# Attention block: first graph layer of one batch interleaved tile by tile with the second layer of the batch before it, on TensorE, ScalarE and VectorE

A Trainium2 kernel in raw Bass, reviewed for correctness before it was run.

## The reference

~~~python
import numpy as np
import jax
import jax.numpy as jnp
def _softmax(x, axis=-1):
    return jax.nn.softmax(x, axis=axis)
def _gelu(x):
    return jax.nn.gelu(x, approximate=True)
def _silu(x):
    return jax.nn.silu(x)
def _sigmoid(x):
    return jax.nn.sigmoid(x)
def _layernorm(x, axis=-1, eps=1e-05):
    m = jnp.mean(x, axis=axis, keepdims=True)
    v = jnp.var(x, axis=axis, keepdims=True)
    return (x - m) / jnp.sqrt(v + eps)
def _scatter_add(tgt, idx, src, axis=0):
    return tgt.at[idx].add(src)
def _segment_sum(src, seg, n):
    return jax.ops.segment_sum(src, seg, n)
kernel_name = 'mk_xattn_ffn_d1_seqx_r4_78718a'
def setup_inputs(seed: int=0):
    np.random.seed(seed)
    _w = jnp.asarray
    def _rec_inputs():
        import jax
        import jax.numpy as jnp
        _rk = jax.random.key(seed)
        x = 0.01048 + 0.1018 * jax.random.normal(jax.random.fold_in(_rk, 1), (4, 512, 512), jnp.float32)
        _lenS = 512 - jax.random.randint(jax.random.fold_in(_rk, 7), (4,), 0, max(1, 512 // 4) + 1, jnp.int32)
        _lenS2 = 512 - jax.random.randint(jax.random.fold_in(_rk, 8), (4,), 0, max(1, 512 // 4) + 1, jnp.int32)
        _ctx_512P = jax.random.normal(jax.random.fold_in(_rk, 11), (4, 16, 128), jnp.float32)
        _ctx_512c = jax.random.dirichlet(jax.random.fold_in(_rk, 511), 0.3 * jnp.ones((16,), jnp.float32), (4, 512))
        _ctx_512t = jnp.einsum('bsk,bkd->bsd', _ctx_512c, _ctx_512P)
        _ctx_512t = _ctx_512t * jax.lax.rsqrt(jnp.mean(jnp.square(_ctx_512t)) + 1e-12) * 0.953939
        ctx_512 = -0.000292821 + 1.00034 * (_ctx_512t + 0.3 * jax.random.normal(jax.random.fold_in(_rk, 611), (4, 512, 128), jnp.float32))
        return (x, ctx_512)
    x, ctx_512 = _rec_inputs()
    def _L0_xattn_setup():
        import jax, jax.numpy as jnp
        import numpy as np
        LRELU_ALPHA = 0.2
        MASK_VAL = -10000000000.0
        B, N, F_IN = (4, 512, 128)
        H, F_OUT = (8, 64)
        F_HID = H * F_OUT
        def gat_layer(x, adj, W, a_self, a_neigh, b):
            feat = jnp.einsum('nf,hfo->hno', x, W)
            attn_self = jnp.einsum('hno,ho->hn', feat, a_self)
            attn_neigh = jnp.einsum('hno,ho->hn', feat, a_neigh)
            e = attn_self[:, :, None] + attn_neigh[:, None, :]
            e = jax.nn.leaky_relu(e, LRELU_ALPHA)
            e = e + MASK_VAL * (1.0 - adj)[None, :, :]
            alpha = jax.nn.softmax(e, axis=-1)
            out = jnp.einsum('hnm,hmo->hno', alpha, feat) + b[:, None, :]
            out = jnp.transpose(out, (1, 0, 2)).reshape(out.shape[1], -1)
            return jax.nn.elu(out)
        key = jax.random.key(seed)
        ks = jax.random.split(key, 10)
        feats = jax.random.normal(ks[0], (B, N, F_IN), dtype=jnp.float32)
        a = (jax.random.uniform(ks[1], (B, N, N)) < 0.01).astype(jnp.float32)
        adj = jnp.maximum(a, jnp.eye(N, dtype=jnp.float32)[None])
        s0 = 1.0 / np.sqrt(F_IN)
        s1 = 1.0 / np.sqrt(F_HID)
        return {'feats': feats, 'adj': adj, 'W0': jax.random.normal(ks[2], (H, F_IN, F_OUT), dtype=jnp.float32) * s0, 'a_self0': jax.random.normal(ks[3], (H, F_OUT), dtype=jnp.float32) * 0.1, 'a_neigh0': jax.random.normal(ks[4], (H, F_OUT), dtype=jnp.float32) * 0.1, 'b0': jnp.zeros((H, F_OUT), dtype=jnp.float32), 'W1': jax.random.normal(ks[5], (H, F_HID, F_OUT), dtype=jnp.float32) * s1, 'a_self1': jax.random.normal(ks[6], (H, F_OUT), dtype=jnp.float32) * 0.1, 'a_neigh1': jax.random.normal(ks[7], (H, F_OUT), dtype=jnp.float32) * 0.1, 'b1': jnp.zeros((H, F_OUT), dtype=jnp.float32)}
    _L0_xattn_all = _L0_xattn_setup()
    _L0_xattn_in = {k: v for k, v in _L0_xattn_all.items() if k in ('W0', 'a_self0', 'a_neigh0', 'b0', 'W1', 'a_self1', 'a_neigh1', 'b1')}
    del _L0_xattn_all
    def _L0_ffn_setup():
        import jax, jax.numpy as jnp
        import numpy as np
        E = 64
        K = 6
        CAP = 128
        SCALE = 1.0
        H = 512
        I = 192
        SI = I * 2
        B, S = (2, 256)
        def _moe(x, gate_w, gate_up_proj, down_proj, shared_gate_w, shared_up_w, shared_down_w):
            b, s, h = x.shape
            T = b * s
            xf = x.reshape(T, h)
            scores = jax.nn.softmax(xf @ gate_w.T, axis=-1)
            topk_w, topk_idx = jax.lax.top_k(scores, K)
            topk_w = topk_w * SCALE
            flat_e = topk_idx.reshape(-1)
            order = jnp.argsort(flat_e)
            sorted_e = flat_e[order]
            sorted_tok = (order // K).astype(jnp.int32)
            sorted_w = topk_w.reshape(-1)[order]
            counts = jnp.zeros((E,), jnp.int32).at[flat_e].add(1)
            offsets = jnp.cumsum(counts) - counts
            pos = jnp.arange(T * K, dtype=jnp.int32) - offsets[sorted_e]
            buf_tok = jnp.full((E, CAP), T, jnp.int32).at[sorted_e, pos].set(sorted_tok, mode='drop')
            buf_w = jnp.zeros((E, CAP), x.dtype).at[sorted_e, pos].set(sorted_w, mode='drop')
            xp = jnp.concatenate([xf, jnp.zeros((1, h), x.dtype)], axis=0)
            gx = xp[buf_tok]
            gu = jnp.einsum('ech,ehi->eci', gx, gate_up_proj)
            g, u = jnp.split(gu, 2, axis=-1)
            hid = jax.nn.silu(g) * u
            eo = jnp.einsum('eci,eih->ech', hid, down_proj) * buf_w[..., None]
            routed = jnp.zeros((T + 1, h), x.dtype).at[buf_tok.reshape(-1)].add(eo.reshape(-1, h))[:T]
            shared = jax.nn.silu(xf @ shared_gate_w.T) * (xf @ shared_up_w.T) @ shared_down_w.T
            return (routed + shared).reshape(b, s, h)
        key = jax.random.key(seed)
        ks = jax.random.split(key, 7)
        x = jax.random.normal(ks[0], (B, S, H), jnp.float32)
        gate_w = jax.random.normal(ks[1], (E, H), jnp.float32) * 0.02
        gate_up_proj = jax.random.normal(ks[2], (E, H, 2 * I), jnp.float32) * 0.02
        down_proj = jax.random.normal(ks[3], (E, I, H), jnp.float32) * 0.02
        shared_gate_w = jax.random.normal(ks[4], (SI, H), jnp.float32) * 0.02
        shared_up_w = jax.random.normal(ks[5], (SI, H), jnp.float32) * 0.02
        shared_down_w = jax.random.normal(ks[6], (H, SI), jnp.float32) * 0.02
        return dict(x=x, gate_w=gate_w, gate_up_proj=gate_up_proj, down_proj=down_proj, shared_gate_w=shared_gate_w, shared_up_w=shared_up_w, shared_down_w=shared_down_w)
    _L0_ffn_all = _L0_ffn_setup()
    _L0_ffn_in = {k: v for k, v in _L0_ffn_all.items() if k in ('gate_w', 'gate_up_proj', 'down_proj', 'shared_gate_w', 'shared_up_w', 'shared_down_w')}
    del _L0_ffn_all
    return {'x': x, 'ctx_512': ctx_512, 'L0_xattn_W0': _L0_xattn_in['W0'], 'L0_xattn_a_self0': _L0_xattn_in['a_self0'], 'L0_xattn_a_neigh0': _L0_xattn_in['a_neigh0'], 'L0_xattn_b0': _L0_xattn_in['b0'], 'L0_xattn_W1': _L0_xattn_in['W1'], 'L0_xattn_a_self1': _L0_xattn_in['a_self1'], 'L0_xattn_a_neigh1': _L0_xattn_in['a_neigh1'], 'L0_xattn_b1': _L0_xattn_in['b1'], 'L0_ffn_gate_w': _L0_ffn_in['gate_w'], 'L0_ffn_gate_up_proj': _L0_ffn_in['gate_up_proj'], 'L0_ffn_down_proj': _L0_ffn_in['down_proj'], 'L0_ffn_shared_gate_w': _L0_ffn_in['shared_gate_w'], 'L0_ffn_shared_up_w': _L0_ffn_in['shared_up_w'], 'L0_ffn_shared_down_w': _L0_ffn_in['shared_down_w']}
def reference(x, ctx_512, L0_xattn_W0, L0_xattn_a_self0, L0_xattn_a_neigh0, L0_xattn_b0, L0_xattn_W1, L0_xattn_a_self1, L0_xattn_a_neigh1, L0_xattn_b1, L0_ffn_gate_w, L0_ffn_gate_up_proj, L0_ffn_down_proj, L0_ffn_shared_gate_w, L0_ffn_shared_up_w, L0_ffn_shared_down_w):
    import jax
    import jax.numpy as jnp
    def _L0_xattn_ref(feats, adj, W0, a_self0, a_neigh0, b0, W1, a_self1, a_neigh1, b1):
        import jax, jax.numpy as jnp
        import numpy as np
        LRELU_ALPHA = 0.2
        MASK_VAL = -10000000000.0
        B, N, F_IN = (4, 512, 128)
        H, F_OUT = (8, 64)
        F_HID = H * F_OUT
        def gat_layer(x, adj, W, a_self, a_neigh, b):
            feat = jnp.einsum('nf,hfo->hno', x, W)
            attn_self = jnp.einsum('hno,ho->hn', feat, a_self)
            attn_neigh = jnp.einsum('hno,ho->hn', feat, a_neigh)
            e = attn_self[:, :, None] + attn_neigh[:, None, :]
            e = jax.nn.leaky_relu(e, LRELU_ALPHA)
            e = e + MASK_VAL * (1.0 - adj)[None, :, :]
            alpha = jax.nn.softmax(e, axis=-1)
            out = jnp.einsum('hnm,hmo->hno', alpha, feat) + b[:, None, :]
            out = jnp.transpose(out, (1, 0, 2)).reshape(out.shape[1], -1)
            return jax.nn.elu(out)
        def per_graph(x, a):
            h = gat_layer(x, a, W0, a_self0, a_neigh0, b0)
            return gat_layer(h, a, W1, a_self1, a_neigh1, b1)
        return jax.vmap(per_graph)(feats, adj)
    def _L0_ffn_ref(x, gate_w, gate_up_proj, down_proj, shared_gate_w, shared_up_w, shared_down_w):
        import jax, jax.numpy as jnp
        import numpy as np
        E = 64
        K = 6
        CAP = 128
        SCALE = 1.0
        H = 512
        I = 192
        SI = I * 2
        B, S = (2, 256)
        def _moe(x, gate_w, gate_up_proj, down_proj, shared_gate_w, shared_up_w, shared_down_w):
            b, s, h = x.shape
            T = b * s
            xf = x.reshape(T, h)
            scores = jax.nn.softmax(xf @ gate_w.T, axis=-1)
            topk_w, topk_idx = jax.lax.top_k(scores, K)
            topk_w = topk_w * SCALE
            flat_e = topk_idx.reshape(-1)
            order = jnp.argsort(flat_e)
            sorted_e = flat_e[order]
            sorted_tok = (order // K).astype(jnp.int32)
            sorted_w = topk_w.reshape(-1)[order]
            counts = jnp.zeros((E,), jnp.int32).at[flat_e].add(1)
            offsets = jnp.cumsum(counts) - counts
            pos = jnp.arange(T * K, dtype=jnp.int32) - offsets[sorted_e]
            buf_tok = jnp.full((E, CAP), T, jnp.int32).at[sorted_e, pos].set(sorted_tok, mode='drop')
            buf_w = jnp.zeros((E, CAP), x.dtype).at[sorted_e, pos].set(sorted_w, mode='drop')
            xp = jnp.concatenate([xf, jnp.zeros((1, h), x.dtype)], axis=0)
            gx = xp[buf_tok]
            gu = jnp.einsum('ech,ehi->eci', gx, gate_up_proj)
            g, u = jnp.split(gu, 2, axis=-1)
            hid = jax.nn.silu(g) * u
            eo = jnp.einsum('eci,eih->ech', hid, down_proj) * buf_w[..., None]
            routed = jnp.zeros((T + 1, h), x.dtype).at[buf_tok.reshape(-1)].add(eo.reshape(-1, h))[:T]
            shared = jax.nn.silu(xf @ shared_gate_w.T) * (xf @ shared_up_w.T) @ shared_down_w.T
            return (routed + shared).reshape(b, s, h)
        return _moe(x, gate_w, gate_up_proj, down_proj, shared_gate_w, shared_up_w, shared_down_w)
    x = x + _L0_xattn_ref(ctx_512, _layernorm(x, axis=-1), L0_xattn_W0, L0_xattn_a_self0, L0_xattn_a_neigh0, L0_xattn_b0, L0_xattn_W1, L0_xattn_a_self1, L0_xattn_a_neigh1, L0_xattn_b1)
    x = x + _L0_ffn_ref(_layernorm(x, axis=-1), L0_ffn_gate_w, L0_ffn_gate_up_proj, L0_ffn_down_proj, L0_ffn_shared_gate_w, L0_ffn_shared_up_w, L0_ffn_shared_down_w)
    return x
_drawn_inputs = setup_inputs
def setup_inputs(seed=0):
    import zlib
    import numpy as np
    out = dict(_drawn_inputs(seed))
    spreads = {'L0_xattn_b0': (0.0, 0.1), 'L0_xattn_b1': (0.0, 0.1)}
    factors = {'L0_ffn_gate_w': 8.0,
     'L0_ffn_gate_up_proj': 8.0,
     'L0_ffn_down_proj': 8.0,
     'L0_ffn_shared_gate_w': 8.0,
     'L0_ffn_shared_up_w': 8.0,
     'L0_ffn_shared_down_w': 8.0}
    for name, (base, spread) in spreads.items():
        noise = np.random.default_rng([zlib.crc32(name.encode()), seed]).standard_normal(out[name].shape)
        drawn = base * np.exp(spread * noise) if base else spread * noise
        out[name] = jnp.asarray(drawn.astype(out[name].dtype))
    for name, factor in factors.items():
        out[name] = (out[name] * factor).astype(out[name].dtype)
    return out
~~~

## The kernel before

This version passed the check below.

Parts that the change does not touch are left out, as marked.

~~~python
from contextlib import ExitStack
import concourse.bass as bass
import concourse.mybir as mybir
F32 = mybir.dt.float32
U32 = mybir.dt.uint32
I32 = mybir.dt.int32
ALU = mybir.AluOpType
ACT = mybir.ActivationFunctionType
AX_X = mybir.AxisListType.X
RMAX = bass.bass_isa.ReduceOp.max
P = 128
B, N, D = 4, 512, 512
FIN, H, O = 128, 8, 64
T = B * N
NT = T // P
TB = N // P
KC = D // P
E, TOPK, CAP = 64, 6, 128
I = 192
IH = I // 2
SI = 2 * I
SC = SI // P
ROW = D + E
EPS = 1e-5
LRELU = 0.2
MASK_VAL = -1e10
U = 4
EXP_FLOOR = -87.336
HALF = T // 2
FORCE_GENERAL = False
def due(value):
    return not (isinstance(value, int) and value <= 0)
def turns(engine, n):
    yield 0
# ... lines 35 to 38 left out
def allocate(nc, ctx, k):
    def sb(name, shape, dt=F32):
        return ctx.enter_context(nc.sbuf_tensor(name, shape, dt))
# ... lines 42 to 53 left out
    k.psum = [ctx.enter_context(nc.psum_tensor(f"bank{i}", [P, 512], F32)) for i in range(8)]
def attention_block(nc, k, a):
    with ExitStack() as ctx:
        def sb(name, shape, dt=F32):
            return ctx.enter_context(nc.sbuf_tensor(name, shape, dt))
        def sem(name):
            return ctx.enter_context(nc.semaphore(name))
        w0 = sb("w0", [P, H * O])
        w1 = sb("w1", [P, KC, H * O])
        absw = sb("absw", [P, KC + 1, H * O])
        b0t = sb("b0t", [P, KC])
        b1bc = sb("b1bc", [P, H * O])
        nodes = sb("nodes", [P, NT, FIN])
# ... lines 67 to 82 left out
        lead = sb("lead", [P, NT])
        ctxT = sb("ctxT", [P, 2, N])
        h1T = sb("h1T", [P, 2, KC, N])
        ex1 = sb("ex1", [P, 2, N])
        re1 = sb("re1", [P, 2, N])
        s2 = sb("s2", [P, 2, H * O])
        ex2 = sb("ex2", [P, 2, H * O])
        re2 = sb("re2", [P, 2, H * O])
        feat = sb("feat", [P, 2, TB, H * O])
        picked = sb("picked", [P, 2, TB, H * O])
# ... lines 93 to 106 left out
        picked_in = [[sem(f"picked_in{j}_{t}") for t in range(TB)] for j in range(2)]
        gT_done, gT_sb = sem("gT_done"), sem("gT_sb")
        l1_done, l1_exp, h1_ready = (sem(s) for s in ("l1_done", "l1_exp", "h1_ready"))
        l2_done, s2_ready, l2_exp, z2_ready, x2_ready = (sem(s) for s in ("l2_done", "s2_ready", "l2_exp", "z2_ready", "x2_ready"))
        absw_done, colsum_done, abs_small, bounds_ready, reduced, rstd_ready, var_ready, rows_ready = (
            sem(s) for s in ("absw_done", "colsum_done", "abs_small", "bounds_ready", "reduced", "rstd_ready", "var_ready", "rows_ready"))
# ... lines 113 to 115 left out
        bank = k.psum
        GT, L1, L2 = bank[0], bank[1:3], bank[3:5]
        CS = bank[5:7]
        WT = bank[1:3]
# ... lines 120 to 128 left out
        with nc.Block() as block:
            @block.sync
            def _(sp):
# ... lines 132 to 137 left out
                load_nodes(0)
                sp.dma_start(w0[:].rearrange("f (h o) -> f h o", h=H),
                             a["W0"].rearrange("h f o -> f h o")).then_inc(w_in, 16)
                sp.dma_start(b0t[:], a["b0"].rearrange("h o -> (h o)").rearrange("(c p) -> p c", p=P),
                             allow_slow_non_contiguous=True).then_inc(w_in, 16)
                load_nodes(1)
                load_x(0)
                for c in range(KC):
                    sp.dma_start(w1[:, c, :].rearrange("f (h o) -> f h o", h=H),
                                 a["W1"][:, c * P:(c + 1) * P, :].rearrange("h f o -> f h o")).then_inc(w1_in, 16)
                sp.dma_start(b1bc[:], a["b1"].rearrange("h o -> (h o)").rearrange("(u d) -> u d", u=1)
# ... lines 149 to 153 left out
                load_nodes(3)
                for j, name in enumerate(("a_self0", "a_neigh0", "a_self1", "a_neigh1", "b0")):
                    sp.dma_start(small[:, j, :], a[name]).then_inc(small_in, 16)
                sp.dma_start(gate_raw[:], a["gate_w"]).then_inc(raw_in, 16)
                sp.dma_start(raw[:, 0:SC, :], a["sh_gate"].rearrange("(s p) d -> p s d", p=P)).then_inc(raw_in, 16)
                sp.dma_start(raw[:, SC:2 * SC, :], a["sh_up"].rearrange("(s p) d -> p s d", p=P)).then_inc(raw_in, 16)
                sp.dma_start(raw_down[:], a["sh_down"].rearrange("(c p) s -> p c s", p=P)).then_inc(raw_in, 16)
                for b in range(B):
                    sp.wait_ge(z2_ready, (b + 1) * TB)
                    sp.dma_start(a[f"feat_dram{b}"].rearrange("(t p) d -> p t d", p=P),
                                 feat[:, b % 2]).then_inc(feat_out[b % 2], 16)
            @block.gpsimd
            def _(pool):
                nc.gpsimd.memset(k.ident[:], 0.0).then_inc(pch, 1)
                pool.wait_ge(pch, 1)
                nc.gpsimd.affine_select(out=k.ident[:], in_=k.ident[:], compare_op=ALU.not_equal, fill=1.0,
                                        base=0, pattern=[[-1, P]], channel_multiplier=1)
                nc.gpsimd.memset(k.ones[:], 1.0)
                nc.gpsimd.memset(k.mhalf[:], -0.5).then_inc(consts, 1)
                nc.gpsimd.iota(iota_ei[:], pattern=[[1, E]], base=0, channel_multiplier=0).then_inc(pch, 1)
                for u in range(2):
                    pool.wait_ge(pch, u + 2)
                    nc.gpsimd.iota(order_i[u * E:(u + 1) * E, :], pattern=[[-2 * P, NT // 2], [-1, P]],
                                   base=3 * T - u * P, channel_multiplier=0).then_inc(pch, 1)
                pool.wait_ge(pch, 4)
                nc.gpsimd.tensor_copy(k.iota_e[:], iota_ei[:])
                nc.gpsimd.tensor_copy(k.order[:], order_i[:])
                def store_node(b):
                    pool.wait_ge(node_ready, b + 1)
                    pool.dma_start(a[f"node_dram{b}"].rearrange("(t p) u -> p (t u)", p=P),
                                   node[:, b * TB:(b + 1) * TB], allow_slow_non_contiguous=True).then_inc(node_stored[b % 2], 16)
                def node_of_node(b):
                    pool.wait_ge(node_stored[b % 2], 16 * (b // 2 + 1))
                    for t in range(b * TB, (b + 1) * TB):
                        pool.indirect_dma_start(
                            node2[:, t:t + 1], None, a[f"node_dram{b}"],
                            bass.IndirectOffsetOnAxis(ap=node[:, t:t + 1], axis=0)).then_inc(node2_in[b % 2], 16)
                def pick(b):
                    pool.wait_ge(node2_in[b % 2], 16 * TB * (b // 2 + 1))
                    pool.wait_ge(feat_out[b % 2], 16 * (b // 2 + 1))
                    if b >= 2:
                        pool.wait_ge(x2_ready, (b - 1) * TB)
                    for t in range(TB):
                        pool.indirect_dma_start(
                            picked[:, b % 2, t, :], None, a[f"feat_dram{b}"],
                            bass.IndirectOffsetOnAxis(ap=node2[:, b * TB + t:b * TB + t + 1], axis=0)).then_inc(picked_in[b % 2][t], 16)
                def add(b):
                    for t in range(TB):
                        n = b * TB + t
                        pool.wait_ge(picked_in[b % 2][t], 16 * (b // 2 + 1))
                        nc.gpsimd.tensor_tensor(k.x[:, n, :], k.x[:, n, :], picked[:, b % 2, t, :], ALU.add).then_inc(x2_ready, 1)
                store_node(0)
                node_of_node(0)
                store_node(1)
                node_of_node(1)
                pick(0)
                add(0)
                store_node(2)
                node_of_node(2)
                pick(1)
                store_node(3)
                add(1)
                node_of_node(3)
                pick(2)
                pool.wait_ge(var_ready, 1)
                nc.gpsimd.tensor_tensor(rstd[:], rstd[:], k.mhalf[:], ALU.pow).then_inc(rstd_ready, 1)
                pool.wait_ge(bounds_ready, 2)
                nc.gpsimd.partition_all_reduce(bounds_max[:, 0:3], bounds[:, 0:3], H, RMAX).then_inc(reduced, 1)
                nc.gpsimd.partition_all_reduce(rowstat_max[:, 0:1], rowstat[:, 0:1], P, RMAX).then_inc(reduced, 1)
                pick(3)
                pool.wait_ge(rows_ready, 1)
                nc.gpsimd.partition_all_reduce(rowstat_max[:, 1:2], rowstat[:, 1:2], P, RMAX).then_inc(reduced, 1)
                pool.wait_ge(var2_ready, B - 1)
                nc.gpsimd.tensor_tensor(k.rstd[:, 0:(B - 1) * TB], k.rstd[:, 0:(B - 1) * TB], k.mhalf[:, 0:(B - 1) * TB], ALU.pow)
            @block.tensor
            def _(pe):
                def first_layer(b):
                    pe.wait_ge(nodes_in[b], 16)
                    if b:
                        pe.wait_ge(gT_sb, b)
                    for t in range(TB):
                        last = nc.tensor.transpose(GT[:, t * P:(t + 1) * P], nodes[:, b * TB + t, :], k.ident[:])
                    last.then_inc(gT_done, 1)
                    pe.wait_ge(gT_sb, b + 1)
                    for c in range(KC):
                        m = b * KC + c
                        if m >= 2:
                            pe.wait_ge(l1_exp, m - 1)
                        nc.tensor.matmul(L1[c % 2][:], w0[:, c * P:(c + 1) * P], ctxT[:, b % 2, :],
                                         start=True, stop=True).then_inc(l1_done, 1)
                def second_layer(b):
                    for t in range(TB):
                        n = b * TB + t
                        if n >= 2:
                            pe.wait_ge(s2_ready, n - 1)
                        for c in range(KC):
                            if t == 0:
                                pe.wait_ge(h1_ready, b * KC + c + 1)
                            last = nc.tensor.matmul(L2[t % 2][:], h1T[:, b % 2, c, t * P:(t + 1) * P], w1[:, c, :],
                                                    start=(c == 0), stop=(c == KC - 1))
                        last.then_inc(l2_done, 1)
                pe.wait_ge(consts, 1)
                pe.wait_ge(w_in, 32)
                first_layer(0)
                pe.wait_ge(w1_in, 16 * (KC + 1))
                for b in range(B):
                    if b + 1 < B:
                        first_layer(b + 1)
                    second_layer(b)
                    if b == 1:
                        pe.wait_ge(absw_done, KC + 1)
                        nc.tensor.matmul(CS[0][:], k.ones[:], absw[:, KC, :], start=True, stop=True)
                        for c in range(KC):
                            last = nc.tensor.matmul(CS[1][:], k.ones[:], absw[:, c, :], start=(c == 0), stop=(c == KC - 1))
                        last.then_inc(colsum_done, 1)
                pe.wait_ge(raw_in, 64)
                for j, (parts, r, dst) in enumerate(wt):
                    if j >= 2:
                        pe.wait_ge(wT_sb, j - 1)
                    for q, src in enumerate(parts):
                        last = nc.tensor.transpose(WT[j % 2][:, q * r:(q + 1) * r], src, k.ident[0:r, 0:r])
                    last.then_inc(wT_done, 1)
            @block.scalar
            def _(act):
                def first_layer(b):
                    act.wait_ge(gT_done, b + 1)
                    if b >= 2:
                        act.wait_ge(l1_done, (b - 1) * KC)
                    nc.scalar.activation(ctxT[:, b % 2, :], GT[:], ACT.Copy).then_inc(gT_sb, 1)
                    for c in range(KC):
                        m = b * KC + c
                        act.wait_ge(l1_done, m + 1)
                        if m >= 2:
                            act.wait_ge(h1_ready, m - 1)
                        nc.scalar.activation(ex1[:, c % 2, :], L1[c % 2][:], ACT.Exp, bias=b0t[:, c:c + 1])
                        nc.scalar.activation(re1[:, c % 2, :], L1[c % 2][:], ACT.Relu,
                                             bias=b0t[:, c:c + 1]).then_inc(l1_exp, 1)
                act.wait_ge(w_in, 32)
                first_layer(0)
                for b in range(B):
                    if b + 1 < B:
                        first_layer(b + 1)
                    for t in range(TB):
                        n = b * TB + t
                        act.wait_ge(s2_ready, n + 1)
                        if n >= 2:
                            act.wait_ge(z2_ready, n - 1)
                        nc.scalar.activation(ex2[:, t % 2, :], s2[:, t % 2, :], ACT.Exp)
                        nc.scalar.activation(re2[:, t % 2, :], s2[:, t % 2, :], ACT.Relu).then_inc(l2_exp, 1)
                        if b == 0 and t == 0:
                            nc.scalar.activation(absw[:, KC, :], w0[:], ACT.Abs).then_inc(absw_done, 1)
                        if b == 0:
                            act.wait_ge(w1_in, 16 * (KC + 1))
                            nc.scalar.activation(absw[:, t, :], w1[:, t, :], ACT.Abs).then_inc(absw_done, 1)
                    if b == 1:
                        act.wait_ge(small_in, 80)
                        for j in range(4):
                            nc.scalar.activation(small[:, j, :], small[:, j, :], ACT.Abs,
                                                 accum_out=bounds[:, 3 + j:4 + j]).then_inc(abs_small, 1)
                        nc.scalar.activation(small[:, 4, :], small[:, 4, :], ACT.Abs).then_inc(abs_small, 1)
                    if b == 2:
                        act.wait_ge(gT_done, B)
                        nc.scalar.activation(nodes[:], nodes[:], ACT.Abs).then_inc(abs_small, 1)
                for j, (parts, r, dst) in enumerate(wt):
                    act.wait_ge(wT_done, j + 1)
                    nc.scalar.activation(dst, WT[j % 2][:, 0:r * len(parts)], ACT.Copy).then_inc(wT_sb, 1)
            @block.vector
            def _(dve):
                chain = [0]
                def link(ins):
                    chain[0] += 1
                    ins.then_inc(vch, 1)
                    dve.wait_ge(vch, chain[0])
                def first_layer(b):
                    for c in range(KC):
                        m = b * KC + c
                        dve.wait_ge(l1_exp, m + 1)
                        if b >= 2 and c == 0:
                            dve.wait_ge(l2_done, (b - 1) * TB)
                        nc.vector.scalar_tensor_tensor(h1T[:, b % 2, c, :], ex1[:, c % 2, :], -1.0,
                                                       re1[:, c % 2, :], ALU.add, ALU.min).then_inc(h1_ready, 1)
                def elu2(n):
                    b, t, s = n // TB, n % TB, n % 2
                    dve.wait_ge(l2_exp, n + 1)
                    if b >= 2 and t == 0:
                        dve.wait_ge(feat_out[b % 2], 16)
                    nc.vector.scalar_tensor_tensor(feat[:, b % 2, t, :], ex2[:, s, :], -1.0, re2[:, s, :],
                                                   ALU.add, ALU.min).then_inc(z2_ready, 1)
                ahead = [4, 4, 5, 5, 6, 7, 9, 10, 12, 14, 15] + [NT] * 6
                def largest(n):
                    if n % TB == 0:
                        dve.wait_ge(x_in[n // TB], 16)
                    nc.vector.max(top[:, n, :], k.x[:, n, :]).then_inc(top_ready, 1)
                    nc.vector.bn_stats(bn[:, n, :], k.x[:, n, :]).then_inc(bn_ready, 1)
                    dve.wait_ge(top_ready, n + 1)
                    nc.vector.max_index(top_ix[:, n, :], top[:, n, :], k.x[:, n, :]).then_inc(ix_ready, 1)
                    if n % TB == TB - 1:
                        b = n // TB
                        dve.wait_ge(ix_ready, n + 1)
                        nc.vector.tensor_copy(node[:, b * TB:(b + 1) * TB], top_ix[:, b * TB:(b + 1) * TB, 0]).then_inc(node_ready, 1)
                def add(b):
                    for t in range(TB):
                        n = b * TB + t
                        dve.wait_ge(picked_in[b % 2][t], 16 * (b // 2 + 1))
                        last = nc.vector.tensor_tensor(k.x[:, n, :], k.x[:, n, :], picked[:, b % 2, t, :], ALU.add)
                    link(last)
                def second_layer(b):
                    for t in range(TB):
                        n = b * TB + t
                        dve.wait_ge(l2_done, n + 1)
                        if n >= 2:
                            dve.wait_ge(l2_exp, n - 1)
                        nc.vector.tensor_tensor(s2[:, t % 2, :], L2[t % 2][:], b1bc[:], ALU.add).then_inc(s2_ready, 1)
                        if n:
                            elu2(n - 1)
                        for j in range(ahead[n], ahead[n + 1]):
                            largest(j)
                        if n == NT - 3:
                            moments(0)
                        if n == NT - 2:
                            dve.wait_ge(abs_small, 6)
                            nc.vector.tensor_reduce(rowstat[:, 0:1], nodes[:].rearrange("p t f -> p (t f)"),
                                                    AX_X, ALU.max).then_inc(bounds_ready, 1)
                def moments(b):
                    if b < 2:
                        dve.wait_ge(x2_ready, (b + 1) * TB)
                    for t in range(b * TB, (b + 1) * TB):
                        last = nc.vector.bn_stats(bn2[:, t, :], k.x[:, t, :])
                    link(last)
                    for t in range(b * TB, (b + 1) * TB):
                        last = nc.vector.bn_aggr(k.mv[:, t, :], bn2[:, t, :])
                    link(last)
                    nc.vector.tensor_scalar(k.rstd[:, b * TB:(b + 1) * TB], k.mv[:, b * TB:(b + 1) * TB, 1],
                                            EPS, None, ALU.add).then_inc(var2_ready, 1)
                first_layer(0)
                for t in range(TB):
                    largest(t)
                for b in range(B - 1):
                    first_layer(b + 1)
                    second_layer(b)
                dve.wait_ge(bn_ready, NT)
                for t in range(NT):
                    last = nc.vector.bn_aggr(mv[:, t, :], bn[:, t, :])
                link(last)
                nc.vector.tensor_scalar(rstd[:], mv[:, :, 1], EPS, None, ALU.add).then_inc(var_ready, 1)
                dve.wait_ge(abs_small, 5)
                nc.vector.tensor_tensor(bounds[:, 0:1], bounds[:, 3:4], bounds[:, 4:5], ALU.add)
                nc.vector.tensor_tensor(bounds[:, 1:2], bounds[:, 5:6], bounds[:, 6:7], ALU.add)
                nc.vector.tensor_reduce(bounds[:, 2:3], small[:, 4, :], AX_X, ALU.max).then_inc(bounds_ready, 1)
                dve.wait_ge(colsum_done, 1)
                nc.vector.tensor_reduce(colsum[:, 0:1], CS[0][:], AX_X, ALU.max)
                nc.vector.tensor_reduce(colsum[:, 1:2], CS[1][:], AX_X, ALU.max)
                second_layer(B - 1)
                elu2(NT - 1)
                moments(1)
                add(B - 2)
                moments(2)
                link(nc.vector.tensor_tensor(gap[:], top[:, :, 0], top[:, :, 1], ALU.subtract))
                link(nc.vector.tensor_tensor(lead[:], top[:, :, 0], mv[:, :, 0], ALU.subtract))
                dve.wait_ge(rstd_ready, 1)
                link(nc.vector.tensor_tensor(gap[:], gap[:], rstd[:], ALU.mult))
                link(nc.vector.tensor_tensor(lead[:], lead[:], rstd[:], ALU.mult))
                link(nc.vector.scalar_tensor_tensor(lead[:], lead[:], -1.0, lead[:], ALU.mult, ALU.max))
                link(nc.vector.tensor_scalar(lead[:], lead[:], 1.0, 6e-7, ALU.add, ALU.mult))
                link(nc.vector.scalar_tensor_tensor(gap[:], gap[:], -0.99, lead[:], ALU.mult, ALU.add))
                nc.vector.tensor_reduce(rowstat[:, 1:2], gap[:], AX_X, ALU.max).then_inc(rows_ready, 1)
                dve.wait_ge(reduced, 2)
                f = fin
                link(nc.vector.tensor_tensor(f[:, 0:1], rowstat_max[0:1, 0:1], colsum[0:1, 0:1], ALU.mult))
                link(nc.vector.tensor_tensor(f[:, 1:2], f[:, 0:1], bounds_max[0:1, 2:3], ALU.add))
                link(nc.vector.tensor_tensor(f[:, 1:2], f[:, 1:2], colsum[0:1, 1:2], ALU.mult))
                link(nc.vector.tensor_tensor(f[:, 0:1], f[:, 0:1], bounds_max[0:1, 0:1], ALU.mult))
                link(nc.vector.scalar_tensor_tensor(f[:, 1:2], f[:, 1:2], bounds_max[0:1, 1:2], f[:, 0:1],
                                                    ALU.mult, ALU.add))
                link(nc.vector.tensor_scalar(f[:, 1:2], f[:, 1:2], -2.1 / MASK_VAL, -120.0 / MASK_VAL, ALU.mult, ALU.add))
                add(B - 1)
                dve.wait_ge(reduced, 3)
                link(nc.vector.tensor_tensor(f[:, 2:3], f[:, 1:2], rowstat_max[0:1, 1:2], ALU.add))
                link(nc.vector.tensor_scalar(f[:, 3:4], f[:, 2:3], 0.0, -1.0, ALU.is_lt, ALU.mult))
                link(nc.vector.tensor_scalar(k.flag[:], f[:, 3:4], 1.0, None, ALU.add))
                if FORCE_GENERAL:
                    link(nc.vector.memset(k.flag[:], 1))
def general_block(nc, k, a):
    with ExitStack() as ctx:
        def sb(name, shape, dt=F32):
            return ctx.enter_context(nc.sbuf_tensor(name, shape, dt))
        loaded = ctx.enter_context(nc.semaphore("g_loaded"))
        nodes_in = ctx.enter_context(nc.semaphore("g_nodes_in"))
        g_passed = ctx.enter_context(nc.semaphore("g_passed"))
        xg = sb("g_x", [P, TB, D])
        cg = sb("g_ctx", [P, TB, FIN])
        bn = sb("g_bn", [P, TB, 6])
        mv = sb("g_mv", [P, TB, 2])
        rstd = sb("g_rstd", [P, TB])
        mhalf = sb("g_mhalf", [P, TB])
        mask = sb("g_mask", [P, TB, N])
        inT = sb("g_inT", [P, KC, N])
        feat = sb("g_feat", [P, TB, H * O])
        work = sb("g_work", [P, TB, N])
        attn = sb("g_attn", [P, 2, TB, H])
        diag = sb("g_diag", [P, TB, P])
        e = sb("g_e", [P, TB, N])
        pT = sb("g_pT", [P, TB, N])
        nmax = sb("g_nmax", [P, TB])
        total = sb("g_total", [P, TB])
        o = sb("g_o", [P, TB, H * O])
        w0 = sb("g_w0", [P, 1, H * O])
        w1 = sb("g_w1", [P, KC, H * O])
        avec = sb("g_avec", [P, 6, H * O])
        bank = k.psum
        def stage(vector=None, scalar=None, tensor=None, gpsimd=None, sync=None):
            with nc.Block() as block:
                if vector:
                    block.vector(lambda dve: vector())
                if scalar:
                    block.scalar(lambda act: scalar())
                if tensor:
                    block.tensor(lambda pe: tensor())
# ... lines 472 to 477 left out
        def load_weights(sp):
            sp.dma_start(w0[:, 0, :].rearrange("f (h o) -> f h o", h=H), a["W0"].rearrange("h f o -> f h o")).then_inc(loaded, 16)
            for c in range(KC):
                sp.dma_start(w1[:, c, :].rearrange("f (h o) -> f h o", h=H),
                             a["W1"][:, c * P:(c + 1) * P, :].rearrange("h f o -> f h o")).then_inc(loaded, 16)
            for j, name in enumerate(("a_self0", "a_neigh0", "b0", "a_self1", "a_neigh1", "b1")):
# ... lines 484 to 494 left out
        def layer(chunks, w, at):
# ... lines 496 to 506 left out
            with nc.Fori(0, H) as h:
                stage(vector=each(lambda t: nc.vector.tensor_scalar(
                    diag[:, t, :], k.ident[:], attn[:, 1, t, bass.ds(h, 1)], None, ALU.mult)))
                stage(tensor=each(lambda t: nc.tensor.matmul(bank[5][:, t * P:(t + 1) * P], k.ones[:], diag[:, t, :],
                                                             start=True, stop=True)))
                stage(vector=each(lambda t: nc.vector.tensor_scalar(
                    e[:, t, :], bank[5][:], attn[:, 0, t, bass.ds(h, 1)], None, ALU.add)))
# ... lines 514 to 516 left out
                stage(vector=each(lambda t: nc.vector.tensor_scalar(work[:, t, :], e[:, t, :], nmax[:, t:t + 1], None, ALU.subtract)))
                stage(scalar=each(lambda t: nc.scalar.activation(e[:, t, :], work[:, t, :], ACT.Exp, accum_out=total[:, t:t + 1])))
                stage(tensor=each(lambda q: nc.tensor.transpose(bank[q // TB][:, (q % TB) * P:(q % TB + 1) * P],
                                                                e[:, q // TB, (q % TB) * P:(q % TB + 1) * P], k.ident[:]), TB * TB),
# ... lines 521 to 530 left out
            stage(vector=each(lambda t: nc.vector.tensor_tensor(o[:, t, :], o[:, t, :], avec[:, at + 2, :], ALU.add)))
            stage(scalar=lambda: nc.scalar.activation(flat(work[:]), flat(o[:]), ACT.Exp))
            stage(vector=lambda: nc.vector.tensor_scalar(flat(work[:]), flat(work[:]), 1.0, -1.0, ALU.min, ALU.add))
            stage(vector=lambda: nc.vector.tensor_tensor(flat(o[:]), flat(o[:]), flat(work[:]), ALU.max))
        with nc.Fori(0, B) as b:
# ... lines 536 to 550 left out
            stage(vector=lambda: nc.vector.tensor_scalar(flat(mask[:]), flat(mask[:]), MASK_VAL, None, ALU.mult))
            layer(1, w0, 0)
            stage(tensor=each(lambda q: nc.tensor.transpose(bank[q // TB][:, (q % TB) * P:(q % TB + 1) * P],
                                                            o[:, q % TB, (q // TB) * P:(q // TB + 1) * P], k.ident[:]), KC * TB))
            stage(scalar=each(lambda c: nc.scalar.activation(inT[:, c, :], bank[c][:], ACT.Copy), KC))
            layer(KC, w1, 3)
            stage(vector=lambda: nc.vector.tensor_tensor(xg[:], xg[:], o[:], ALU.add))
            stage(vector=each(lambda t: nc.vector.bn_stats(bn[:, t, :], xg[:, t, :])))
# ... lines 559 to 564 left out
def experts_block(nc, k, a):
    with ExitStack() as ctx:
        def sb(name, shape, dt=F32):
            return ctx.enter_context(nc.sbuf_tensor(name, shape, dt))
        def sem(name):
            return ctx.enter_context(nc.semaphore(name))
# ... lines 571 to 625 left out
        XT, LG, UP, SD = bank[0:2], bank[2], bank[3:7], bank[0:2]
        LEFT, LT = (bank[2], bank[7]), bank[7]
        GT, GU, HT, DN = (bank[2], bank[7]), bank[3:5], bank[5], bank[6]
        with nc.Block() as block:
# ... lines 630 to 655 left out
            def _(pool):
                pool.wait_ge(var_ready, 1)
                nc.gpsimd.tensor_tensor(k.rstd[:, (B - 1) * TB:NT], k.rstd[:, (B - 1) * TB:NT], k.mhalf[:, 0:TB], ALU.pow).then_inc(rstd_ready, 1)
                def scatter(e, u):
                    if not (isinstance(e, int) and e == 0):
                        if due(e * 16):
                            pool.wait_ge(scat, e * 16)
# ... lines 663 to 677 left out
                def gather_ahead(n, i, u):
                    e, s = n + U - 1, (u + U - 1) % U
                    if not (isinstance(n, int) and n == 0):
                        if due(n):
                            pool.wait_ge(gT_done, n)
# ... lines 683 to 690 left out
                def turn(i, last):
                    for u in range(U):
                        n = i * U + u
                        if not (last and u > 0):
                            gather_ahead(n, i, u)
                        scatter(n, u)
                pool.wait_ge(x3_out, 16 * B)
                for i in turns(pool, E // U - 1):
                    turn(i, False)
                turn(E // U - 1, True)
                pool.wait_ge(scat, 16 * E)
            @block.tensor
# ... lines 703 to 819 left out
            @block.scalar
            def _(act):
                def transposed(b):
                    for t in range(TB):
                        n = b * TB + t
                        act.wait_ge(xT_done, n + 1)
                        nc.scalar.activation(xnT[:, :, n * P:(n + 1) * P], XT[t % 2][:].rearrange("p (c q) -> p c q", c=KC),
                                             ACT.Copy).then_inc(xT_sb, 1)
                def logits_copy(b):
                    act.wait_ge(lgT_done, b + 1)
                    if b:
                        act.wait_ge(logits, b)
                    nc.scalar.activation(lgT[:], LG[0:E, :], ACT.Copy).then_inc(lgT_sb, 1)
                def gate_exp(b):
                    act.wait_ge(nmax_ready, b + 1)
                    if b:
                        act.wait_ge(rows_full, b)
                    for t in range(TB):
                        last = nc.scalar.activation(ex[:, t, :], lg[:, t, :], ACT.Exp, bias=nmax[:, t:t + 1],
                                                    accum_out=esum[:, t:t + 1])
                    last.then_inc(exp_done, 1)
                def silu(b, s):
                    m = b * SC + s
                    act.wait_ge(sup_done, 2 * m + 1)
                    if m >= 2:
                        act.wait_ge(shid_ready, m - 1)
                    nc.scalar.activation(sg[:, m % 2, :], UP[2 * (m % 2)][:], ACT.Silu).then_inc(sg_ready, 1)
                transposed(0)
# ... lines 848 to 867 left out
                def gx_copy(n, u):
                    act.wait_ge(gT_done, n + 1)
                    nc.scalar.activation(gxT[:, u % 2, :, :].rearrange("p c q -> p (c q)"), GT[u % 2][:],
                                         ACT.Copy).then_inc(gxT_ready, 1)
                def step(i, u, last_step):
                    n = i * U + u
                    act.wait_ge(gu_done, n + 1)
                    if due(n):
                        act.wait_ge(hid_ready, n)
                    nc.scalar.activation(eg[:], GU[u % 2][:, 0:I], ACT.Silu).then_inc(eg_ready, 1)
                    if not last_step:
                        gx_copy(n + 1, u + 1)
                gx_copy(0, 0)
                for i in turns(act, E // U - 1):
                    for u in range(U):
                        step(i, u, False)
# ... lines 884 to 886 left out
            def _(dve):
# ... lines 888 to 948 left out
                def shared_up(b, s):
                    m = b * SC + s
                    dve.wait_ge(sup_done, 2 * m + 2)
                    dve.wait_ge(sg_ready, m + 1)
                    if s == 0 and b >= 2:
                        dve.wait_ge(sdn_done, (b - 1) * TB)
                    nc.vector.tensor_tensor(shid[:, b % 2, s, :], UP[2 * (m % 2) + 1][:], sg[:, m % 2, :], ALU.mult).then_inc(shid_ready, 1)
# ... lines 956 to 970 left out
                R = CAP // 8
# ... lines 972 to 1026 left out
                def step(i, u, first):
                    n = i * U + u
                    dve.wait_ge(gT_done, n + 1)
                    if not (isinstance(n, int) and n < 2):
                        if due(n - 1):
                            dve.wait_ge(y_ready, n - 1)
# ... lines 1033 to 1058 left out
_INS = {"x": "x", "ctx_512": "ctx", "L0_xattn_W0": "W0", "L0_xattn_a_self0": "a_self0",
# ... lines 1060 to 1063 left out
def kernel(**inputs):
# ... lines 1065 to 1069 left out
    for name, short in _INS.items():
# ... lines 1071 to 1074 left out
        a[short] = nc.dram_tensor(f"in_{short}", v.shape, mybir.dt.from_np(v.dtype), kind="ExternalInput").ap()
    a["out"] = nc.dram_tensor("out", (T, D), F32, kind="ExternalOutput").ap()
    for b in range(B):
        a[f"node_dram{b}"] = nc.dram_tensor(f"node_dram{b}", (N, 1), U32, kind="Internal").ap()
        a[f"feat_dram{b}"] = nc.dram_tensor(f"feat_dram{b}", (N, D), F32, kind="Internal").ap()
    a["rows_dram"] = nc.dram_tensor("rows_dram", (T, ROW), F32, kind="Internal").ap()
# ... lines 1081 to 1084 left out
~~~

## The change

The attention block used to run the whole first layer of batch `b + 1` before the second layer of batch `b` on each engine. The new version splits both layers into per-tile steps and alternates them, so that while one engine works on a second-layer tile another has a first-layer tile ready. The node transposes and their copies become steps of their own, issued one batch ahead, and the weight `Abs` passes on ScalarE move from batch 0 to batch 1, away from the start of the pipeline.

~~~diff
--- before.py
+++ after.py
@@ -226,41 +226,47 @@
                 pool.wait_ge(var2_ready, B - 1)
                 nc.gpsimd.tensor_tensor(k.rstd[:, 0:(B - 1) * TB], k.rstd[:, 0:(B - 1) * TB], k.mhalf[:, 0:(B - 1) * TB], ALU.pow)
             @block.tensor
             def _(pe):
-                def first_layer(b):
+                def transposes(b):
                     pe.wait_ge(nodes_in[b], 16)
                     if b:
                         pe.wait_ge(gT_sb, b)
                     for t in range(TB):
                         last = nc.tensor.transpose(GT[:, t * P:(t + 1) * P], nodes[:, b * TB + t, :], k.ident[:])
                     last.then_inc(gT_done, 1)
-                    pe.wait_ge(gT_sb, b + 1)
+                def first_layer(b, c):
+                    m = b * KC + c
+                    if c == 0:
+                        pe.wait_ge(gT_sb, b + 1)
+                    if m >= 2:
+                        pe.wait_ge(l1_exp, m - 1)
+                    nc.tensor.matmul(L1[c % 2][:], w0[:, c * P:(c + 1) * P], ctxT[:, b % 2, :],
+                                     start=True, stop=True).then_inc(l1_done, 1)
+                def second_layer(b, t):
+                    n = b * TB + t
+                    if n >= 2:
+                        pe.wait_ge(s2_ready, n - 1)
                     for c in range(KC):
-                        m = b * KC + c
-                        if m >= 2:
-                            pe.wait_ge(l1_exp, m - 1)
-                        nc.tensor.matmul(L1[c % 2][:], w0[:, c * P:(c + 1) * P], ctxT[:, b % 2, :],
-                                         start=True, stop=True).then_inc(l1_done, 1)
-                def second_layer(b):
-                    for t in range(TB):
-                        n = b * TB + t
-                        if n >= 2:
-                            pe.wait_ge(s2_ready, n - 1)
-                        for c in range(KC):
-                            if t == 0:
-                                pe.wait_ge(h1_ready, b * KC + c + 1)
-                            last = nc.tensor.matmul(L2[t % 2][:], h1T[:, b % 2, c, t * P:(t + 1) * P], w1[:, c, :],
-                                                    start=(c == 0), stop=(c == KC - 1))
-                        last.then_inc(l2_done, 1)
+                        if t == 0:
+                            pe.wait_ge(h1_ready, b * KC + c + 1)
+                        last = nc.tensor.matmul(L2[t % 2][:], h1T[:, b % 2, c, t * P:(t + 1) * P], w1[:, c, :],
+                                                start=(c == 0), stop=(c == KC - 1))
+                    last.then_inc(l2_done, 1)
                 pe.wait_ge(consts, 1)
                 pe.wait_ge(w_in, 32)
-                first_layer(0)
+                transposes(0)
+                for c in range(KC):
+                    first_layer(0, c)
+                transposes(1)
                 pe.wait_ge(w1_in, 16 * (KC + 1))
                 for b in range(B):
-                    if b + 1 < B:
-                        first_layer(b + 1)
-                    second_layer(b)
+                    for t in range(TB):
+                        if b + 1 < B:
+                            first_layer(b + 1, t)
+                        if b + 2 < B and t == TB - 1:
+                            transposes(b + 2)
+                        second_layer(b, t)
                     if b == 1:
                         pe.wait_ge(absw_done, KC + 1)
                         nc.tensor.matmul(CS[0][:], k.ones[:], absw[:, KC, :], start=True, stop=True)
                         for c in range(KC):
@@ -274,37 +280,44 @@
                         last = nc.tensor.transpose(WT[j % 2][:, q * r:(q + 1) * r], src, k.ident[0:r, 0:r])
                     last.then_inc(wT_done, 1)
             @block.scalar
             def _(act):
-                def first_layer(b):
+                def copy_nodes(b):
                     act.wait_ge(gT_done, b + 1)
                     if b >= 2:
                         act.wait_ge(l1_done, (b - 1) * KC)
                     nc.scalar.activation(ctxT[:, b % 2, :], GT[:], ACT.Copy).then_inc(gT_sb, 1)
-                    for c in range(KC):
-                        m = b * KC + c
-                        act.wait_ge(l1_done, m + 1)
-                        if m >= 2:
-                            act.wait_ge(h1_ready, m - 1)
-                        nc.scalar.activation(ex1[:, c % 2, :], L1[c % 2][:], ACT.Exp, bias=b0t[:, c:c + 1])
-                        nc.scalar.activation(re1[:, c % 2, :], L1[c % 2][:], ACT.Relu,
-                                             bias=b0t[:, c:c + 1]).then_inc(l1_exp, 1)
+                def first_layer(b, c):
+                    m = b * KC + c
+                    act.wait_ge(l1_done, m + 1)
+                    if m >= 2:
+                        act.wait_ge(h1_ready, m - 1)
+                    nc.scalar.activation(ex1[:, c % 2, :], L1[c % 2][:], ACT.Exp, bias=b0t[:, c:c + 1])
+                    nc.scalar.activation(re1[:, c % 2, :], L1[c % 2][:], ACT.Relu,
+                                         bias=b0t[:, c:c + 1]).then_inc(l1_exp, 1)
+                def second_layer(b, t):
+                    n = b * TB + t
+                    act.wait_ge(s2_ready, n + 1)
+                    if n >= 2:
+                        act.wait_ge(z2_ready, n - 1)
+                    nc.scalar.activation(ex2[:, t % 2, :], s2[:, t % 2, :], ACT.Exp)
+                    nc.scalar.activation(re2[:, t % 2, :], s2[:, t % 2, :], ACT.Relu).then_inc(l2_exp, 1)
                 act.wait_ge(w_in, 32)
-                first_layer(0)
+                copy_nodes(0)
+                for c in range(KC):
+                    first_layer(0, c)
+                copy_nodes(1)
                 for b in range(B):
-                    if b + 1 < B:
-                        first_layer(b + 1)
-                    for t in range(TB):
-                        n = b * TB + t
-                        act.wait_ge(s2_ready, n + 1)
-                        if n >= 2:
-                            act.wait_ge(z2_ready, n - 1)
-                        nc.scalar.activation(ex2[:, t % 2, :], s2[:, t % 2, :], ACT.Exp)
-                        nc.scalar.activation(re2[:, t % 2, :], s2[:, t % 2, :], ACT.Relu).then_inc(l2_exp, 1)
-                        if b == 0 and t == 0:
+                    for t in range(TB):
+                        if b + 1 < B:
+                            first_layer(b + 1, t)
+                        if b + 2 < B and t == TB - 1:
+                            copy_nodes(b + 2)
+                        second_layer(b, t)
+                        if b == 1 and t == 0:
                             nc.scalar.activation(absw[:, KC, :], w0[:], ACT.Abs).then_inc(absw_done, 1)
-                        if b == 0:
                             act.wait_ge(w1_in, 16 * (KC + 1))
+                        if b == 1:
                             nc.scalar.activation(absw[:, t, :], w1[:, t, :], ACT.Abs).then_inc(absw_done, 1)
                     if b == 1:
                         act.wait_ge(small_in, 80)
                         for j in range(4):
@@ -323,16 +336,15 @@
                 def link(ins):
                     chain[0] += 1
                     ins.then_inc(vch, 1)
                     dve.wait_ge(vch, chain[0])
-                def first_layer(b):
-                    for c in range(KC):
-                        m = b * KC + c
-                        dve.wait_ge(l1_exp, m + 1)
-                        if b >= 2 and c == 0:
-                            dve.wait_ge(l2_done, (b - 1) * TB)
-                        nc.vector.scalar_tensor_tensor(h1T[:, b % 2, c, :], ex1[:, c % 2, :], -1.0,
-                                                       re1[:, c % 2, :], ALU.add, ALU.min).then_inc(h1_ready, 1)
+                def first_layer(b, c):
+                    m = b * KC + c
+                    dve.wait_ge(l1_exp, m + 1)
+                    if b >= 2 and c == 0:
+                        dve.wait_ge(l2_done, (b - 1) * TB)
+                    nc.vector.scalar_tensor_tensor(h1T[:, b % 2, c, :], ex1[:, c % 2, :], -1.0,
+                                                   re1[:, c % 2, :], ALU.add, ALU.min).then_inc(h1_ready, 1)
                 def elu2(n):
                     b, t, s = n // TB, n % TB, n % 2
                     dve.wait_ge(l2_exp, n + 1)
                     if b >= 2 and t == 0:
@@ -359,8 +371,10 @@
                     link(last)
                 def second_layer(b):
                     for t in range(TB):
                         n = b * TB + t
+                        if b + 1 < B:
+                            first_layer(b + 1, t)
                         dve.wait_ge(l2_done, n + 1)
                         if n >= 2:
                             dve.wait_ge(l2_exp, n - 1)
                         nc.vector.tensor_tensor(s2[:, t % 2, :], L2[t % 2][:], b1bc[:], ALU.add).then_inc(s2_ready, 1)
@@ -384,13 +398,13 @@
                         last = nc.vector.bn_aggr(k.mv[:, t, :], bn2[:, t, :])
                     link(last)
                     nc.vector.tensor_scalar(k.rstd[:, b * TB:(b + 1) * TB], k.mv[:, b * TB:(b + 1) * TB, 1],
                                             EPS, None, ALU.add).then_inc(var2_ready, 1)
-                first_layer(0)
+                for c in range(KC):
+                    first_layer(0, c)
                 for t in range(TB):
                     largest(t)
                 for b in range(B - 1):
-                    first_layer(b + 1)
                     second_layer(b)
                 dve.wait_ge(bn_ready, NT)
                 for t in range(NT):
                     last = nc.vector.bn_aggr(mv[:, t, :], bn[:, t, :])
~~~

## The check

The check is the build for the chip, then a run in the instruction-level simulator with its race detector on. The run must end, and the outputs must be finite and agree with the reference within bounds. The ways it can end:

A. it passes
B. a data race: two accesses to the same memory (SBUF, PSUM or DRAM) that nothing orders, a PSUM bank conflict among them
C. a semaphore race: a wait that different increments can meet, or an increment or clear that is not ordered with a wait and can change what the wait sees
D. deadlock or hang: instructions wait on each other for ever, whether the build finds the cycle, the simulator stops, or the run times out
E. NaN or inf turns up in an output or on the way
F. wrong values: finite, but they differ from the reference by more than the check allows
G. a read of memory that was never written or still holds another tile's data, or an access out of bounds
H. the build refuses the kernel: no space, an operand or instruction that the hardware rules do not allow, or a check of the builder such as low-precision accumulation
I. the chip stops the program with an error

## The review, before the run

**Program order.** `KC` and `TB` are both 4, so passing `t` as `c` covers every chunk. On all three engines the first-layer tiles still run in the order m = 0..15 and the second-layer tiles n = 0..15. Every cumulative wait on `l1_done`, `l1_exp`, `h1_ready`, `l2_done`, `s2_ready`, `l2_exp` and `z2_ready` therefore keeps its meaning. Each has one incrementing engine.

**GT (bank 0).** `transposes(b)` waits `gT_sb >= b`, so copies 0..b-1 have finished reading. `copy_nodes(b)` waits `gT_done >= b + 1`. Safe.

**ctxT.** `copy_nodes(2)` overwrites half 0 after `l1_done >= 4`, and `copy_nodes(3)` overwrites half 1 after `l1_done >= 8`. The matmuls read after `gT_sb >= b + 1`, taken at `c == 0`. Safe.

**L1 (banks 1, 2) and ex1/re1.** Matmul m waits `l1_exp >= m - 1`, so tile m-2 has been read. ScalarE waits `h1_ready >= m - 1` before reusing ex1. VectorE waits `l1_exp >= m + 1`. Safe.

**h1T.** VectorE writes batch 2 into half 0 after `l2_done >= 4`, and batch 3 into half 1 after `l2_done >= 8`. In the new order these writes start at n = 4 and n = 8, and TensorE has issued the matmuls they need by then. TensorE reads after `h1_ready >= b * KC + c + 1` at `t == 0`.

**L2, s2, ex2, feat.** The waits `s2_ready >= n - 1`, `l2_exp >= n - 1`, `z2_ready >= n - 1` and `feat_out` are unchanged.

**WT shares banks 1 and 2 with L1.** The late weight transposes carry no direct wait on `l1_exp`. TensorE passes `h1_ready >= 16` in `second_layer(3, 0)` first. That implies `l1_exp >= 16`, so all ScalarE reads of L1 are done.

**Deadlock, the place that deserves the least trust.** Take slot n = (b, t).
- TensorE `first_layer(b+1, t)` needs ScalarE's tile two back. `second_layer(b, t)` needs `s2_ready >= n - 1` and, at t = 0, `h1_ready` up to 4(b+1). VectorE supplies the latter in slot n-1 or earlier.
- ScalarE runs `first_layer(b+1, t)` before it waits `s2_ready >= n + 1`. VectorE's slot n needs exactly that `l1_exp`, then `l2_done >= n + 1`, and then gives `s2_ready`.
- VectorE's `elu2(n-1)` needs `l2_exp >= n`, from ScalarE's previous slot. ScalarE's `z2_ready >= n - 1` needs `elu2(n-2)`, from VectorE's slot n-1.
- At t = 3, TensorE issues `transposes(b+2)` after `first_layer(b+1, 3)`. ScalarE calls `copy_nodes(b+2)` at the matching point. Its `gT_done >= b + 3` does not wait on `second_layer(b, 3)`.
- `first_layer(1, 0)` needs `gT_sb >= 2`, and `transposes(1)` and `copy_nodes(1)` both precede the loop.

Every dependency goes to an earlier slot or an earlier step of the same slot, so there is no cycle.

**absw.** All five increments now come in batch 1. TensorE's `absw_done >= KC + 1` stands after `second_layer(1, 3)`, which gives ScalarE everything it needs to reach `absw[:, 3, :]`. The `w1_in` wait precedes the first `w1` read. VectorE waits `colsum_done` only after `second_layer(2)`.

**nodes.** The in-place `Abs` waits `gT_done >= B`, and `transposes(3)` is issued in batch 1, so it is ordered and reachable.

**GpSimd and the node chain.** The `largest` schedule still covers tiles 0..15 by n = 10. Its positions relative to `elu2` and `moments` do not change, so the adds into `k.x` keep their ordering.

**PSUM conflicts.** The two live layers use banks 0, 1-2, 3-4 and 5-6 separately. The PSUM page of the Trainium skill puts conflicts at bank and quadrant level. Any bank shared between two engines here is guarded by a semaphore.

**Numerics and build.** The compute instructions, operands and start/stop flags are the same as before; only their order differs. There is no new allocation.

Chances: A 93%, B 2%, C 1%, D 2%, E 0.3%, F 0.7%, G 0.4%, H 0.4%, I 0.2%.

Forecast: A.

## The result

The version passed the check.

## Which parts matter

Each of these was run through the same check:

- the change without its part at lines 278 to 307 (from `def first_layer(b):`) of the kernel before: passed the check

## Why

**Counters keep their meaning.** The new loops call the same steps in the same order within each layer, because `KC` and `TB` are both 4 and `first_layer(b + 1, t)` covers every chunk. First-layer tiles run m = 0 to 15 and second-layer tiles n = 0 to 15 on TensorE, ScalarE and VectorE. Waits such as `pe.wait_ge(l1_exp, m - 1)` and `act.wait_ge(h1_ready, m - 1)` depend only on that order within a layer. What changes is mainly how the two layers are merged, so the main open question was a cycle.

**No cycle.** Call trip (b, t) slot n.
- On ScalarE, `first_layer(b + 1, t)` stands before `second_layer(b, t)`. Its tile is m = n + 4, and it waits for `h1_ready >= n + 3`. At most four of those increments come from before the loop, and any others from VectorE's slots up to n - 2.
- On VectorE, `first_layer(b + 1, t)` also opens the slot. `elu2(n - 1)` closes on `l2_exp >= n`, which ScalarE gives in slot n - 1.
- On TensorE, `pe.wait_ge(s2_ready, n - 1)` reaches back to VectorE's slot n - 2. The `h1_ready` waits at `t == 0` are met by VectorE's slot n - 1 or by the code before the loop.

**A slip that would close a cycle (not run).** Suppose VectorE issued all of `first_layer(b + 1)` after `second_layer(b)`. In ScalarE's code `first_layer(1, 2)`, which waits for `h1_ready >= 5`, stands before `second_layer(0, 2)`, which gives `l2_exp` its third count. In VectorE's code `elu2(2)`, which waits for that third count, would stand before `first_layer(1, 0)`, which gives the fifth `h1_ready`. Each would wait for the other.

**What the part run decides.** With lines 278 to 307 restored, ScalarE ran all of `first_layer(b + 1)` before the second-layer tiles and took the `Abs` passes in batch 0, while TensorE and VectorE kept the new order. That also passed. The result therefore does not rest on ScalarE matching the other two step by step.

There is a reason in the code: the buffers two deep leave room. ScalarE's tile 7 needs `h1_ready >= 6`, and VectorE gives it in slot 1 before `elu2(0)`. TensorE reaches tile 7 after `second_layer(0, 2)`, which needs only `s2_ready >= 1`.

**Buffers reused.** `copy_nodes(2)` overwrites half 0 of `ctxT` after `first_layer(1, 3)` on ScalarE has already waited for `l1_done >= 8`; its own wait asks for 4. VectorE's batch-2 writes to `h1T` start in slot 4, after `l2_done >= 4`. `transposes(b)` waits for `gT_sb >= b`, so bank 0 has been read out.

**The moved `Abs` passes.** All five `absw_done` increments fall in batch 1, and TensorE's `pe.wait_ge(absw_done, KC + 1)` comes after `second_layer(1, 3)`. Had they moved to batch 2 with that wait left alone, ScalarE's `first_layer(3, 0)`, which stands before them, would need a matmul that TensorE issues only after the wait. That would hang (not run).

**WT over L1.** The last transposes write banks 1 and 2 after TensorE has passed `h1_ready >= 16` in `second_layer(3, 0)`, which implies `l1_exp >= 16`.

**Not settled.** No run left out the TensorE or VectorE part, and no timing is shown, so whether the interleaving saves time is open. The body of `load_nodes` and some of the loads are in lines left out; only the pass speaks for them.

## On a chip

The simulator pass says nothing of speed, and no chip run is shown. The PSUM page of the Trainium skill says that two engines meeting in one bank and quadrant raise an error, and that an increment attached to an engine instruction fires on its completion, while one on a trailing nop is not a completion signal; in the code the handovers of `GT`, `L1` and `L2` are semaphores attached to the transposes, matmuls and activations themselves, and to the VectorE add that reads `L2`.

## The review in hindsight

The forecast was right. The step that decided it was the slot argument, which ended "Every dependency goes to an earlier slot or an earlier step of the same slot, so there is no cycle." It was backed by the claim that both layers keep their own tile order, so that each cumulative wait keeps its meaning. The `absw` and `WT` paragraphs closed two places where the change or a shared bank reached beyond the pipeline loop.

The review argued from matched positions on the engines, as in "ScalarE calls `copy_nodes(b+2)` at the matching point." The part run shows that the match is not needed: ScalarE in its old order passes as well. That is an argument stronger than necessary, not a mistake.

## What to carry to other kernels

When two stages of a pipeline over several engines are merged, first check that each stage keeps its own order on every engine, since cumulative semaphore waits depend on that. Then number the slots and write each wait as a producer's slot: any wait that does not reach back to an earlier slot or, in one order of steps common to all engines, to an earlier step of the same slot is where to look for a cycle. For work moved between trips, find the waiter's place in its own engine's code and check that the producer can reach its increment without anything that stands behind that waiter. An engine can sometimes keep a different merge order, as the run with ScalarE's old order shows, but each such mix needs its own check.
